# A change to a kernel

A Trainium2 kernel in raw Bass for eight cores. Each change is traced through the code before it is run; then its result is given, and at the end why.

## The inputs

From the reference program:

~~~python
kernel_name = 'mk_sandwich_d1_jaxref_r8_7ac624'
~~~

The reference program's inputs, by name, type and shape, before any split over the cores:

~~~text
L0_attn_hidden_states: float32 [4, 256, 512]
L0_attn_Wq: float32 [4096, 512]
L0_attn_Wk_down: float32 [256, 512]
L0_attn_Wv_down: float32 [256, 512]
L0_attn_Wk_up: float32 [1024, 256]
L0_attn_Wv_up: float32 [1024, 256]
L0_attn_Wo: float32 [512, 4096]
L0_ffn_gate_w: float32 [16, 512]
L0_ffn_w_gate_up: float32 [16, 256, 512]
L0_ffn_w_down: float32 [16, 512, 128]
L0_ffn_shared_w_gate_up: float32 [1024, 512]
L0_ffn_shared_w_down: float32 [512, 512]
~~~

## The kernel

This version passes the check below. Parts that the changes do not touch are left out, as marked.

~~~python
from contextlib import ExitStack
import concourse.bass as bass
from concourse import mybir
ALU = mybir.AluOpType
ACT = mybir.ActivationFunctionType
AX_X = mybir.AxisListType.X
F32 = mybir.dt.float32
F32R = mybir.dt.float32r
P = 128
EPS = 1e-5
MASKED = -1e30
N_CORES = 8
B, S, HID = 4, 256, 512
OWN, BLOCK = 128, 64
CH = HID // P
NG, HPG, D = 8, 4, 128
LAT = 64
UPC = 2
KT = S // P
EARLY, LATE = slice(0, P), slice(P, P + S)
NE, INTER, SHARED = 16, 128, 512
N_SHARED_PAIRS = SHARED // INTER // 2
PAIRS = N_SHARED_PAIRS + NE // 2
QUARTER = 512
RAW_SLOTS, CUT_SLOTS = 6, 5
PROJECTED = [((), ())] * 2 + [((i,), (i,)) for i in range(NG - 4)] + [((NG - 4,), (NG - 4, NG - 3)), ((NG - 2,), (NG - 2,))]
def weight_stream():
    stream = [("q", 0), ("lat", 0), ("q", 1), ("k", 0), ("v", 0)]
    for i in range(NG):
        stream += [("o", j) for j in PROJECTED[i][0] + PROJECTED[i][1]]
        if i + 2 < NG:
            stream.append(("q", i + 2))
    stream += [("o", NG - 1), ("gu", 0)]
    for u in range(PAIRS):
        if u + 1 < PAIRS:
            stream.append(("gu", u + 1))
        if u >= 1:
            stream.append(("dn", u - 1))
    stream.append(("dn", PAIRS - 1))
    return list(dict.fromkeys(stream))
STREAM = weight_stream()
AT = {what: c for c, what in enumerate(STREAM)}
def quarters(c):
    return 2 if STREAM[c][0] == "dn" else 4
BY_QUARTERS = 2
def piece_quarters(c):
    return 1 if c < BY_QUARTERS else 2
WHOLE = ("k", "v")
CUT = [c for c, (what, _) in enumerate(STREAM) if what not in WHOLE]
RING_AT = {c: n for n, c in enumerate(CUT)}
PIECES = [(c, q) for c in CUT for q in range(0, quarters(c), piece_quarters(c))]
PIECE_AT = {(c, q + j): n for n, (c, q) in enumerate(PIECES) for j in range(piece_quarters(c))}
def pieces_to(what):
    return sum(c <= AT[what] for c, _ in PIECES)
TO_CUT = [("q", i + 3) for i in range(NG - 3)] + [("o", NG - 3), ("o", NG - 1), ("gu", 0)]
FFN_TO_CUT = [("gu", 3)] + [("dn", u) for u in range(1, PAIRS - 2)] + [("dn", PAIRS - 1)] * 2
WARM_START, WARM_FIRST, WARM_MIDDLE = 9, 15, 11
def build_program(nc, x, mask_in, w_q, w_lat, w_k, w_v, w_o, w_gate, w_gu, w_dn, out):
    dram = {"q": w_q, "o": w_o, "gu": w_gu, "dn": w_dn, "lat": w_lat, "k": w_k, "v": w_v}
    with ExitStack() as top:
        def sem(name):
            return top.enter_context(nc.semaphore(name))
        stages = []
        def allocators(stack):
            stages.append(stack)
            def tensor(name, shape, dt=F32):
                return stack.enter_context(nc.sbuf_tensor(name, shape, dt))
            return tensor, lambda name, shape: (tensor(f"{name}_hi", shape, F32R), tensor(f"{name}_lo", shape, F32R))
        def free():
            stages.pop().close()
        def fp(t):
            return t.bitcast(F32)
        psS = top.enter_context(nc.psum_tensor("psS", [P, 2, 512], F32))
        psT = top.enter_context(nc.psum_tensor("psT", [P, 2, 512], F32))
        psO = top.enter_context(nc.psum_tensor("psO", [P, 512], F32))
        psQ = top.enter_context(nc.psum_tensor("psQ", [P, 512], F32))
        psX = top.enter_context(nc.psum_tensor("psX", [P, 512], F32))
        psW = top.enter_context(nc.psum_tensor("psW", [P, 512], F32))
# ... lines 79 to 83 left out
        bank_hid = [psT[:, 0, 0:2 * OWN], psT[:, 1, 0:2 * OWN]]
        bank_y = [psO[:, 0:HID // 2], psQ[:, 0:HID // 2]]
        bank_x1 = [psX[:, 0:2 * P], psQ[:, 0:2 * P]]
        bank_logits = psW[:, 0:NE]
        sb, cut_pair = allocators(top)
        raw = [sb(f"raw{i}", [P, 4 * QUARTER]) for i in range(RAW_SLOTS)]
        cut_hi, cut_lo = zip(*[cut_pair(f"cut{i}", [P, 4 * QUARTER]) for i in range(CUT_SLOTS)])
        ident = sb("ident", [P, P])
        neg_half = sb("neg_half", [P, 1])
        waiter = sb("waiter", [P, 2])
        mask = sb("mask", [P, P + S])
        x_own, xn_own = sb("x_own", [P, HID]), sb("xn_own", [P, HID])
        xT_hi, xT_lo = cut_pair("xT", [P, CH, S])
        bn = sb("bn", [P, 5, 12])
        mean_var = sb("mean_var", [P, 5, 2])
        veps = sb("veps", [P, 5])
        rstd = sb("rstd", [P, 5])
        q_sb = sb("q_sb", [P, HPG * D])
        q_turned = sb("q_turned", [P, 2, HPG, BLOCK])
        smax, nmax = sb("smax", [P, 4]), sb("nmax", [P, 4])
        rsum, rinv = sb("rsum", [P, 4]), sb("rinv", [P, 4])
        w_g = sb("w_g", [P, CH, NE])
        rank = sb("rank", [P, NE])
        gate_p, left, first, second = (sb(n, [P, NE]) for n in ("gate_p", "left", "first", "second"))
        comb = sb("comb", [P, NE])
        top1, top2, low_rank = (sb(n, [P, 1]) for n in ("top1", "top2", "low_rank"))
        tmax, tsum, tinv = (sb(n, [P, 1]) for n in ("tmax", "tsum", "tinv"))
        sb, cut_pair = allocators(ExitStack())
        lat = sb("lat", [P, 2, 2 * UPC, S])[:, :, 0:UPC, :]
        x_other, xn_other = sb("x_other", [P, HID]), sb("xn_other", [P, HID])
        free()
        sb, cut_pair = allocators(ExitStack())
        o_cut = {slot: cut_pair(f"o{slot}", [P, HPG, OWN]) for slot in (1, 2, 0)}
        o_hi, o_lo = zip(*[o_cut[slot] for slot in range(3)])
        pT_hi, pT_lo = cut_pair("pT", [P, 3 * 2 * P])
        probs = sb("probs", [P, 2, P + S])
        k_t = sb("k_t", [P, NG, S])
        v_hi, v_lo = cut_pair("v", [P, KT, NG * D])
        free()
        sb, cut_pair = allocators(ExitStack())
        x1 = sb("x1", [P, HID])
        x1T = sb("x1T", [P, CH, OWN])
        y_mid = sb("y_mid", [P, HID])
        silu = sb("silu", [P, 2, 2 * INTER])
        hid = sb("hid", [P, 2, 2 * INTER])
        hid_hi, hid_lo = cut_pair("hid", [P, 2, 2 * OWN])
        free()
        x_in, xn = (x_own, x_other), (xn_own, xn_other)
        x_landed = [sem(f"x_landed{i}") for i in range(2)]
        mask_landed = sem("mask_landed")
        gate_landed = sem("gate_landed")
        first_landed = [[sem(f"first_landed{c}_{q}") for q in range(4)] for c in range(BY_QUARTERS)]
        raw_landed = [sem(f"raw_landed{i}") for i in range(RAW_SLOTS)]
        out_stored = sem("out_stored")
        const_step, consts_ready = sem("const_step"), sem("consts_ready")
        hi_done, cut_done = sem("hi_done"), sem("cut_done")
        stat_step, veps_done, rstd_done = sem("stat_step"), sem("veps_done"), sem("rstd_done")
        normed = sem("normed")
        turn_mm, xT_hi_done, xT_lo_done = sem("turn_mm"), sem("xT_hi_done"), sem("xT_lo_done")
        lat_mm, lat_even_done, lat_odd_done = sem("lat_mm"), sem("lat_even_done"), sem("lat_odd_done")
        k_mm, k_done = sem("k_mm"), sem("k_done")
        v_mm, v_hi_done, v_lo_done = sem("v_mm"), sem("v_hi_done"), sem("v_lo_done")
        q_mm, q_sb_done, qT_mm = sem("q_mm"), sem("q_sb_done"), sem("qT_mm")
        q_done = sem("q_done")
        score_mm, score_max, nmax_done = sem("score_mm"), sem("score_max"), sem("nmax_done")
        exp_done, rinv_done, prob_done = sem("exp_done"), sem("rinv_done"), sem("prob_done")
        pT_mm, pT_hi_done, pT_lo_done = sem("pT_mm"), sem("pT_hi_done"), sem("pT_lo_done")
        o_mm, o_hi_done, o_lo_done = sem("o_mm"), sem("o_hi_done"), sem("o_lo_done")
        w_mm = sem("w_mm")
        x_centred, a_centred = sem("x_centred"), sem("a_centred")
        x1_added, x1_shifted = sem("x1_added"), sem("x1_shifted")
        x1T_done, router_mm, router_exp, router_step = sem("x1T_done"), sem("router_mm"), sem("router_exp"), sem("router_step")
        gu_mm, silu_done, hid_done = sem("gu_mm"), sem("silu_done"), sem("hid_done")
        hT_mm, hid_hi_done, hid_lo_done = sem("hT_mm"), sem("hid_hi_done"), sem("hid_lo_done")
        d_mm, y_half = sem("d_mm"), sem("y_half")
        y_centred, y_added = sem("y_centred"), sem("y_added")
        def landed(c, q):
            if c < len(first_landed):
                return first_landed[c][q], 16
            slot = c % RAW_SLOTS
            return raw_landed[slot], 16 * (c // RAW_SLOTS + (slot >= len(first_landed)))
        def used_up(c):
            what, i = STREAM[c]
            return {"q": (q_mm, i + 1), "lat": (lat_mm, 4), "k": (k_mm, NG), "v": (v_mm, 4), "o": (w_mm, i + 1),
                    "gu": (gu_mm, i + 1), "dn": (d_mm, i + 1)}[what]
        def is_cut(c, q):
            return cut_done, PIECE_AT[c, q] + 1
        def raw_piece(c, q):
            return raw[c % RAW_SLOTS][:, q * QUARTER:(q + piece_quarters(c)) * QUARTER]
        def cut_piece(slots, c, q):
            return slots[RING_AT[c] % CUT_SLOTS][:, q * QUARTER:(q + piece_quarters(c)) * QUARTER]
        def lat_view(bank, e):
            return bank[LAT * e:LAT * e + LAT, 0:S].rearrange("p (t a c r) -> p r a c t", a=2, c=UPC, r=2)
        X0, X1, A, R, Y = range(5)
        STAT_STEPS = 2
        block = top.enter_context(nc.Block())
        @block.sync
        def _(sp):
            def chunk(c):
                before = c - RAW_SLOTS
                if before >= 0 and STREAM[before][0] in WHOLE:
                    sp.wait_ge(*used_up(before))
                elif before >= 0:
                    sp.wait_ge(cut_done, sum(k <= before for k, _ in PIECES))
                what, i = STREAM[c]
                cols = quarters(c) * QUARTER
                slot = c % RAW_SLOTS
                sp.dma_start(raw[slot][:, 0:cols], dram[what][i]).then_inc(raw_landed[slot], 16)
            sp.dma_start(x_in[0][:], x[0:P]).then_inc(x_landed[0], 16)
            for c in range(len(first_landed)):
                for q in range(4):
                    at = slice(q * QUARTER, (q + 1) * QUARTER)
                    sp.dma_start(raw[c][:, at], dram[STREAM[c][0]][0][:, at]).then_inc(first_landed[c][q], 16)
                    if c == 0 and q == 0:
                        sp.dma_start(x_in[1][:], x[P:2 * P]).then_inc(x_landed[1], 16)
            for c in range(len(first_landed), len(STREAM)):
                chunk(c)
                if c == AT["k", 0]:
                    sp.dma_start(mask[:], mask_in).then_inc(mask_landed, 16)
                if c == RAW_SLOTS:
                    sp.dma_start(w_g[:], w_gate.rearrange("p (c e) -> p c e", c=CH)).then_inc(gate_landed, 16)
            sp.wait_ge(y_added, 1)
            sp.dma_start(out[:, 0:HID // 2], xn[0][:, 0:HID // 2]).then_inc(out_stored, 16)
            sp.wait_ge(out_stored, 32)
        @block.gpsimd
        def _(pool):
            nc.gpsimd.memset(ident[:], 0.0).then_inc(const_step, 1)
            nc.gpsimd.memset(neg_half[:], -0.5).then_inc(const_step, 1)
            pool.wait_ge(const_step, 2)
            nc.gpsimd.affine_select(out=ident[:], in_=ident[:], compare_op=ALU.not_equal, fill=1.0, base=0,
                                    pattern=[[-1, P]], channel_multiplier=1).then_inc(consts_ready, 1)
            def deviation(row):
                pool.wait_ge(veps_done, row + 1)
                nc.gpsimd.tensor_tensor(rstd[:, row:row + 1], veps[:, row:row + 1], neg_half[:],
                                        ALU.pow).then_inc(rstd_done, 1)
            for row in (X0, X1, A, R, Y):
                deviation(row)
        @block.tensor
        def _(pe):
            def three(dst, hi_l, lo_l, hi_r, lo_r, start, stop):
                nc.tensor.matmul(dst, hi_l, hi_r, start=start, stop=False)
                nc.tensor.matmul(dst, hi_l, lo_r, start=False, stop=False)
                return nc.tensor.matmul(dst, lo_l, hi_r, start=False, stop=stop)
            def three_each(dst, pairs, low_ready, start, stop):
                for n, (hi_l, _, (hi_r, lo_r)) in enumerate(pairs):
                    nc.tensor.matmul(dst, hi_l, hi_r, start=start and n == 0, stop=False)
                    nc.tensor.matmul(dst, hi_l, lo_r, start=False, stop=False)
                pe.wait_ge(*low_ready)
                for n, (_, lo_l, (hi_r, _)) in enumerate(pairs):
                    mm = nc.tensor.matmul(dst, lo_l, hi_r, start=False, stop=stop and n == len(pairs) - 1)
                return mm
            def weights(c, cols):
                pe.wait_ge(*is_cut(c, cols.start // QUARTER))
                slot = RING_AT[c] % CUT_SLOTS
                return cut_hi[slot][:, cols], cut_lo[slot][:, cols]
            def whole(c, cols):
                pe.wait_ge(*landed(c, 0))
                return raw[c % RAW_SLOTS][:, cols]
            def keep_warm(n):
                for _ in range(n):
                    nc.tensor.matmul(psX[:, 0:P], ident[:], ident[:], start=True, stop=True)
            def turn_x(t):
                for c in range(CH):
                    if t == 0 and c % 2 == 0:
                        pe.wait_ge(normed, 1 + c // 2)
                    if t == 1 and c == 0:
                        pe.wait_ge(normed, 3)
                    mm = nc.tensor.transpose(bank_x[t][:, c * P:(c + 1) * P], xn[t][:, c * P:(c + 1) * P], ident[:])
                mm.then_inc(turn_mm, 1)
            def queries(g, chs=range(CH)):
                if g:
                    pe.wait_ge(q_sb_done, g)
                if g in (2, 3):
                    pe.wait_ge(k_done, 2 * g + 2)
                pe.wait_ge(xT_hi_done, 1)
                for c in chs:
                    term = (xT_hi[:, c, 0:OWN], xT_lo[:, c, 0:OWN],
                            weights(AT["q", g], slice(c * QUARTER, (c + 1) * QUARTER)))
                    mm = three_each(psQ[:], [term], (xT_lo_done, 1), c == 0, c == CH - 1)
                    if c == CH - 1:
                        mm.then_inc(q_mm, 1)
            def turn_queries(g):
                pe.wait_ge(q_sb_done, g + 1)
                if g:
                    pe.wait_ge(q_done, g)
                for h in range(HPG):
                    mm = nc.tensor.transpose(psX[:, h * P:(h + 1) * P], q_sb[:, h * D:(h + 1) * D], ident[:])
                mm.then_inc(qT_mm, 1)
            def latents():
                pe.wait_ge(xT_lo_done, 2)
                for c, j in [(c, j) for js in ((0, 1), (2, 3)) for c in range(CH) for j in js]:
                    hi, lo = weights(AT["lat", 0], slice(c * QUARTER + j * P, c * QUARTER + (j + 1) * P))
                    mm = three(bank_lat[j][:, 0:S], hi, lo, xT_hi[:, c, :], xT_lo[:, c, :], c == 0, c == CH - 1)
                    if c == CH - 1:
                        mm.then_inc(lat_mm, 1)
            def latents_ready():
                pe.wait_ge(lat_even_done, 8)
                pe.wait_ge(lat_odd_done, 8)
            def keys(g, bank):
                for c in range(UPC):
                    at = c * NG * D + g * D
                    mm = nc.tensor.matmul(bank, whole(AT["k", 0], slice(at, at + D)), lat[:, 0, c, :],
                                          start=c == 0, stop=c == UPC - 1)
                mm.then_inc(k_mm, 1)
            def early_keys(g):
                latents_ready()
                if g >= 2:
                    pe.wait_ge(k_done, g - 1)
                keys(g, bank_k[g % 2][:, 0:S])
            def late_keys(g):
                pe.wait_ge(q_sb_done, g // 2)
                for j in range(2):
                    keys(g + j, psQ[:, j * S:(j + 1) * S])
            def values(n):
                t, half = n % 2, n // 2
                if n >= 2:
                    pe.wait_ge(v_lo_done, n)
                for c in range(UPC):
                    at = c * NG * D + half * QUARTER
                    mm = nc.tensor.matmul(bank_v[n], lat[:, 1, c, t * P:(t + 1) * P],
                                          whole(AT["v", 0], slice(at, at + QUARTER)), start=c == 0, stop=c == UPC - 1)
                mm.then_inc(v_mm, 1)
            def scores(g):
                pe.wait_ge(q_done, g + 1)
                pe.wait_ge(k_done, g + 1)
                if g:
                    pe.wait_ge(score_max, 4 * g)
                for pair in range(2):
                    heads = slice(2 * pair, 2 * pair + 2)
                    nc.tensor.matmul(psS[:, pair, EARLY], q_turned[:, 0, heads, :], k_t[:, g, 0:P], start=True, stop=True)
                    nc.tensor.matmul(psS[:, pair, LATE], q_turned[:, 1, heads, :], k_t[:, g, :], start=True,
                                     stop=True).then_inc(score_mm, 1)
            def turn_probs(g):
                pe.wait_ge(prob_done, 4 * g + 4)
                if g:
                    pe.wait_ge(pT_lo_done, g)
                else:
                    pe.wait_ge(k_done, 4)
                for pair in range(2):
                    to = pair * P
                    nc.tensor.transpose(psT[:, 0, to:to + P], probs[:, pair, 0:P], ident[:])
                    nc.tensor.transpose(psT[:, 0, 2 * P + to:3 * P + to], probs[:, pair, P:2 * P], ident[:])
                    mm = nc.tensor.transpose(psT[:, 1, to:to + P], probs[:, pair, 2 * P:3 * P], ident[:])
                mm.then_inc(pT_mm, 1)
            def attend(g):
# ... lines 329 to 331 left out
                if g % 4 == 0:
                    pe.wait_ge(v_lo_done, 2 * (g // 4) + 2)
                at = slice(g * D, (g + 1) * D)
                tiles = ((psO[:], slice(0, 4 * P)), (psO[:, 2 * P:4 * P], slice(4 * P, 6 * P)))
                for t, (dst, cols) in enumerate(tiles):
                    nc.tensor.matmul(dst, v_hi[:, t, at], pT_hi[:, cols], start=t == 0, stop=False)
                    nc.tensor.matmul(dst, v_lo[:, t, at], pT_hi[:, cols], start=False, stop=False)
                pe.wait_ge(pT_lo_done, g + 1)
                for t, (dst, cols) in enumerate(tiles):
                    mm = nc.tensor.matmul(dst, v_hi[:, t, at], pT_lo[:, cols], start=False, stop=t == 1)
                mm.then_inc(o_mm, 1)
            def project(g, heads):
                pe.wait_ge(o_hi_done, g + 1)
                if g == 0:
                    pe.wait_ge(v_lo_done, 4)
                mm = three_each(psW[:], [(o_hi[g % 3][:, h, :], o_lo[g % 3][:, h, :],
                                          weights(AT["o", g], slice(h * QUARTER, (h + 1) * QUARTER))) for h in heads],
                                (o_lo_done, g + 1), g == 0 and 0 in heads, g == NG - 1 and HPG - 1 in heads)
                if HPG - 1 in heads:
                    mm.then_inc(w_mm, 1)
            pe.wait_ge(consts_ready, 1)
            keep_warm(WARM_START)
# ... lines 354 to 389 left out
            def turn_x1():
                for c in range(CH):
                    if c % 2 == 0:
                        pe.wait_ge(x1_added, 1 + c // 2)
                    mm = nc.tensor.transpose(bank_x1[c // 2][:, c % 2 * P:(c % 2 + 1) * P], x1[:, c * P:(c + 1) * P],
                                             ident[:])
                    if c % 2:
                        mm.then_inc(turn_mm, 1)
            def gate_up(u, chs):
                pe.wait_ge(xT_hi_done, 3 + chs[-1] // 2)
                if u >= 2:
                    pe.wait_ge(hid_done, u - 1)
                for cs in (chs,) if u == 0 else [(c,) for c in chs]:
                    terms = [(xT_hi[:, c, 0:OWN], xT_lo[:, c, 0:OWN],
                              weights(AT["gu", u], slice(c * QUARTER, (c + 1) * QUARTER))) for c in cs]
                    mm = three_each(bank_gu[u % 2], terms, (xT_lo_done, 3 + cs[-1] // 2), 0 in cs, CH - 1 in cs)
                if CH - 1 in chs:
                    mm.then_inc(gu_mm, 1)
            def logits():
                pe.wait_ge(x1T_done, 2)
                pe.wait_ge(gate_landed, 16)
                for c in range(CH):
                    mm = nc.tensor.matmul(bank_logits, x1T[:, c, :], w_g[:, c, :], start=c == 0, stop=c == CH - 1)
                mm.then_inc(router_mm, 1)
            def turn_hidden(u):
                pe.wait_ge(hid_done, u + 1)
                if u >= 2:
                    pe.wait_ge(hid_lo_done, u - 1)
                for j in range(2):
                    mm = nc.tensor.transpose(bank_hid[u % 2][:, j * OWN:(j + 1) * OWN],
                                             hid[:, u % 2, j * INTER:(j + 1) * INTER], ident[:])
                mm.then_inc(hT_mm, 1)
            def down(u):
                pe.wait_ge(hid_hi_done, u + 1)
                ats = [slice(j * OWN, (j + 1) * OWN) for j in range(2)]
                for half in range(2):
                    cols = [slice(j * QUARTER + half * HID // 2, j * QUARTER + (half + 1) * HID // 2) for j in range(2)]
                    terms = [(hid_hi[:, u % 2, ats[j]], hid_lo[:, u % 2, ats[j]], weights(AT["dn", u], cols[j]))
                             for j in range(2)]
                    mm = three_each(bank_y[half], terms, (hid_lo_done, u + 1), u == 0, u == PAIRS - 1)
                    if half == 0 and u == PAIRS - 1:
                        mm.then_inc(y_half, 1)
                mm.then_inc(d_mm, 1)
# ... lines 433 to 444 left out
        def _(dve):
            n_cut, n_stat = [0], [0]
            def cut(n):
                for c, q in PIECES[n_cut[0]:n_cut[0] + n]:
                    n_cut[0] += 1
                    dve.wait_ge(hi_done, n_cut[0])
                    nc.vector.tensor_tensor(cut_piece(cut_lo, c, q), raw_piece(c, q), fp(cut_piece(cut_hi, c, q)),
                                            ALU.subtract).then_inc(cut_done, 1)
            def stats(row, src):
                nc.vector.bn_stats(bn[:, row, 0:6], src).then_inc(stat_step, 1)
                moments(row, bn[:, row, 0:6])
            def moments(row, parts):
                n_stat[0] += STAT_STEPS
                dve.wait_ge(stat_step, n_stat[0] - 1)
                nc.vector.bn_aggr(mean_var[:, row, :], parts).then_inc(stat_step, 1)
                dve.wait_ge(stat_step, n_stat[0])
                nc.vector.tensor_scalar(veps[:, row:row + 1], mean_var[:, row, 1:2], EPS, None,
                                        ALU.add).then_inc(veps_done, 1)
            def normalise(dst, src, row, parts):
                dve.wait_ge(rstd_done, row + 1)
                for part in range(parts):
                    at = slice(part * HID // parts, (part + 1) * HID // parts)
                    nc.vector.tensor_scalar(dst[:, at], src[:, at], mean_var[:, row, 0:1], rstd[:, row:row + 1],
                                            ALU.subtract, ALU.mult).then_inc(normed, 1)
            def low(done_hi, count, dst, src, hi, done, by=1):
                dve.wait_ge(done_hi, count)
                nc.vector.tensor_tensor(dst, src, fp(hi), ALU.subtract).then_inc(done, by)
            def xT_low(t):
                at = slice(t * P, (t + 1) * P)
                low(xT_hi_done, t + 1, xT_lo[:, :, at], bank_x[t].rearrange("p (c q) -> p c q", c=CH),
                    xT_hi[:, :, at], xT_lo_done)
            def odd_latents(j):
                dve.wait_ge(lat_mm, j + 1)
                src, head = lat_view(bank_lat[j], 1), 2 * j + 1
                for r in range(2):
                    nc.vector.tensor_copy(lat[LAT * r:LAT * r + LAT, :, :, head * 32:head * 32 + 32],
                                          src[:, r]).then_inc(lat_odd_done, 1)
            def v_low(n):
                at = slice(n // 2 * QUARTER, (n // 2 + 1) * QUARTER)
                low(v_hi_done, n + 1, v_lo[:, n % 2, at], bank_v[n], v_hi[:, n % 2, at], v_lo_done)
            def o_low(g):
                low(o_hi_done, g + 1, o_lo[g % 3][:].rearrange("p h (e q) -> p h e q", e=2),
                    psO[:].rearrange("p (e h q) -> p h e q", e=2, h=HPG),
                    o_hi[g % 3][:].rearrange("p h (e q) -> p h e q", e=2), o_lo_done)
            def row_max(g):
                for pair in range(2):
                    dve.wait_ge(score_mm, 2 * g + pair + 1)
                    nc.vector.memset(waiter[:, pair:pair + 1], 0.0)
                    for k, cols in enumerate((EARLY, LATE)):
                        i = 2 * pair + k
                        nc.vector.tensor_tensor_reduce(
                            out=probs[:, pair, cols], in0=psS[:, pair, cols], in1=mask[:, cols], scale=float(D) ** -0.5,
                            scalar=-3e38, op0=ALU.add, op1=ALU.max, accum_out=smax[:, i:i + 1]).then_inc(score_max, 1)
                dve.wait_ge(score_max, 4 * g + 4)
                nc.vector.tensor_scalar(nmax[:], smax[:], -1.0, None, ALU.mult).then_inc(nmax_done, 1)
            def normalise_probs(g):
                dve.wait_ge(exp_done, 4 * g + 4)
                nc.vector.reciprocal(rinv[:], rsum[:]).then_inc(rinv_done, 1)
                dve.wait_ge(rinv_done, g + 1)
                for i in range(4):
                    p = probs[:, i // 2, (EARLY, LATE)[i % 2]]
                    nc.vector.tensor_scalar(p, p, rinv[:, i:i + 1], None, ALU.mult).then_inc(prob_done, 1)
            def pT_low(g):
                low(pT_hi_done, g + 1, pT_lo[:], psT[:].rearrange("p a b -> p (a b)")[:, 0:6 * P], pT_hi[:], pT_lo_done)
# ... lines 509 to 511 left out
            stats(X0, x_in[0][:])
            normalise(xn[0], x_in[0], X0, 2)
            xT_low(0)
            cut(1)
            dve.wait_ge(x_landed[1], 16)
            stats(X1, x_in[1][:])
            cut(1)
            normalise(xn[1], x_in[1], X1, 1)
            cut(2)
            xT_low(1)
            nc.vector.tensor_scalar(x_in[0][:], x_in[0][:], mean_var[:, X0, 0:1], None,
                                    ALU.subtract).then_inc(x_centred, 1)
            cut(pieces_to(("lat", 0)) - n_cut[0])
            odd_latents(0)
            odd_latents(1)
            cut(pieces_to(("q", 1)) - n_cut[0])
            odd_latents(2)
            odd_latents(3)
# ... lines 530 to 532 left out
            v_low(0)
            cut(1)
            v_low(1)
            cut(1)
            for i in range(NG):
                todo = pieces_to(TO_CUT[i]) - n_cut[0]
                pT_low(i)
                if i + 1 < NG:
                    row_max(i + 1)
                cut(min(2, todo))
                if i + 1 < NG:
                    normalise_probs(i + 1)
                o_low(i)
                if i < 2:
                    v_low(i + 2)
                cut(todo - min(2, todo))
            cut(2)
            n_router = [NE]
            def then(ins):
                n_router[0] += 1
                ins.then_inc(router_step, 1)
                dve.wait_ge(router_step, n_router[0])
            dve.wait_ge(w_mm, NG)
            stats(A, psW[:])
            nc.vector.tensor_scalar(y_mid[:], psW[:], mean_var[:, A, 0:1], None, ALU.subtract).then_inc(a_centred, 1)
            dve.wait_ge(x_centred, 1)
            dve.wait_ge(a_centred, 1)
            dve.wait_ge(rstd_done, A + 1)
            for half in range(2):
                at = slice(half * HID // 2, (half + 1) * HID // 2)
                nc.vector.scalar_tensor_tensor(out=x1[:, at], in0=y_mid[:, at], scalar=rstd[:, A:A + 1],
                                               in1=x_in[0][:, at], op0=ALU.mult, op1=ALU.add).then_inc(x1_added, 1)
            dve.wait_ge(x1_added, 2)
            stats(R, x1[:])
            for half in range(2):
                cs = slice(2 * half, 2 * half + 2)
                low(xT_hi_done, 3 + half, xT_lo[:, cs, 0:OWN],
                    bank_x1[half].rearrange("p (c q) -> p c q", c=2), xT_hi[:, cs, 0:OWN], xT_lo_done)
            cut(3)
            def route():
                dve.wait_ge(router_mm, 1)
                then(nc.vector.tensor_reduce(tmax[:], bank_logits, AX_X, ALU.max))
                then(nc.vector.tensor_scalar(gate_p[:], bank_logits, tmax[:], None, ALU.subtract))
                dve.wait_ge(router_exp, 1)
                then(nc.vector.tensor_reduce(tsum[:], gate_p[:], AX_X, ALU.add))
                then(nc.vector.reciprocal(tinv[:], tsum[:]))
                then(nc.vector.tensor_scalar(gate_p[:], gate_p[:], tinv[:], None, ALU.mult))
            def choose(best, chosen, among):
                then(nc.vector.tensor_reduce(best[:], among[:], AX_X, ALU.max))
                then(nc.vector.scalar_tensor_tensor(out=chosen[:], in0=among[:], scalar=best[:], in1=rank[:],
                                                    op0=ALU.is_equal, op1=ALU.mult))
                then(nc.vector.tensor_reduce(low_rank[:], chosen[:], AX_X, ALU.max))
                then(nc.vector.tensor_scalar(chosen[:], rank[:], low_rank[:], None, ALU.is_equal))
            def combine():
                then(nc.vector.tensor_tensor(tsum[:], top1[:], top2[:], ALU.add))
                then(nc.vector.reciprocal(tinv[:], tsum[:]))
                then(nc.vector.tensor_tensor(tinv[:], tinv[:], rstd[:, R:R + 1], ALU.mult))
                then(nc.vector.tensor_tensor(first[:], first[:], second[:], ALU.add))
                then(nc.vector.scalar_tensor_tensor(out=comb[:], in0=first[:], scalar=tinv[:], in1=gate_p[:],
                                                    op0=ALU.mult, op1=ALU.mult))
            def hidden(u):
# ... lines 594 to 597 left out
                if u < N_SHARED_PAIRS:
                    nc.vector.scalar_tensor_tensor(
                        out=hid[:, u % 2, :], in0=silu[:, u % 2, :], scalar=rstd[:, R:R + 1],
                        in1=gate_up[:, 2 * INTER:4 * INTER], op0=ALU.mult, op1=ALU.mult).then_inc(hid_done, 1)
                    return
                for j in range(2):
                    e = 2 * (u - N_SHARED_PAIRS) + j
                    at = slice(j * INTER, (j + 1) * INTER)
                    last = nc.vector.scalar_tensor_tensor(
                        out=hid[:, u % 2, at], in0=silu[:, u % 2, at], scalar=comb[:, e:e + 1],
                        in1=gate_up[:, (2 + j) * INTER:(3 + j) * INTER], op0=ALU.mult, op1=ALU.mult)
                last.then_inc(hid_done, 1)
            def hidden_low(u):
                low(hid_hi_done, u + 1, hid_lo[:, u % 2, :], bank_hid[u % 2], hid_hi[:, u % 2, :], hid_lo_done)
            dve.wait_ge(rstd_done, R + 1)
            route()
            nc.vector.tensor_scalar(x1[:], x1[:], mean_var[:, X0, 0:1], None, ALU.add).then_inc(x1_shifted, 1)
            for u in range(PAIRS):
                todo = pieces_to(FFN_TO_CUT[u]) - n_cut[0]
                if u < PAIRS - 1:
                    hidden(u)
                ahead = todo if u >= PAIRS - 2 else (todo + 1) // 2
                cut(ahead)
                if u == PAIRS - 2:
                    hidden(u + 1)
# ... lines 623 to 625 left out
                if u == N_SHARED_PAIRS - 1:
# ... lines 627 to 630 left out
                    todo = ahead
                cut(todo - ahead)
            dve.wait_ge(y_half, 1)
            nc.vector.bn_stats(bn[:, Y, 0:6], bank_y[0])
# ... lines 635 to 637 left out
            for half in range(2):
                at = slice(half * HID // 2, (half + 1) * HID // 2)
                nc.vector.tensor_scalar(y_mid[:, at], bank_y[half], mean_var[:, Y, 0:1], None,
                                        ALU.subtract).then_inc(y_centred, 1)
            dve.wait_ge(x1_shifted, 1)
            dve.wait_ge(rstd_done, Y + 1)
            for half in range(2):
                at = slice(half * HID // 2, (half + 1) * HID // 2)
                dve.wait_ge(y_centred, half + 1)
                nc.vector.scalar_tensor_tensor(out=xn[0][:, at], in0=y_mid[:, at], scalar=rstd[:, Y:Y + 1], in1=x1[:, at],
                                               op0=ALU.mult, op1=ALU.add).then_inc(y_added, 1)
        @block.scalar
        def _(act):
            n_cut = [0]
            def copy(dst, src):
                return nc.scalar.activation(dst, src, ACT.Copy)
            def cut(n):
                for c, q in PIECES[n_cut[0]:n_cut[0] + n]:
                    n_cut[0] += 1
                    act.wait_ge(*landed(c, q))
                    if RING_AT[c] >= CUT_SLOTS:
                        act.wait_ge(*used_up(CUT[RING_AT[c] - CUT_SLOTS]))
                    copy(cut_piece(cut_hi, c, q), raw_piece(c, q)).then_inc(hi_done, 1)
            def high(mm, count, dst, src, done):
                act.wait_ge(mm, count)
                copy(dst, src).then_inc(done, 1)
            def xT_high(t):
                high(turn_mm, t + 1, xT_hi[:, :, t * P:(t + 1) * P], bank_x[t].rearrange("p (c q) -> p c q", c=CH),
                     xT_hi_done)
            def even_latents(j):
                act.wait_ge(lat_mm, j + 1)
                src, head = lat_view(bank_lat[j], 0), 2 * j
                for r in range(2):
                    copy(lat[LAT * r:LAT * r + LAT, :, :, head * 32:head * 32 + 32], src[:, r]).then_inc(lat_even_done, 1)
            def k_out(g):
                act.wait_ge(k_mm, g + 1)
                copy(k_t[:, g, :], bank_k[g % 2][:, 0:S]).then_inc(k_done, 1)
            def late_k_out(g):
                act.wait_ge(k_mm, g + 2)
                two = psQ[:].rearrange("p (g k) -> p g k", g=2)
                copy(k_t[:, g:g + 2, :], two).then_inc(k_done, 2)
            def v_high(n):
                high(v_mm, n + 1, v_hi[:, n % 2, n // 2 * QUARTER:(n // 2 + 1) * QUARTER], bank_v[n], v_hi_done)
            def q_out(g):
                if g:
                    act.wait_ge(qT_mm, g)
                high(q_mm, g + 1, q_sb[:], psQ[:], q_sb_done)
            def q_turn_out(g):
                act.wait_ge(qT_mm, g + 1)
                if g:
                    act.wait_ge(score_mm, 2 * g)
                copy(q_turned[:], psX[:].rearrange("p (h e q) -> p e h q", h=HPG, e=2)).then_inc(q_done, 1)
            def exponentials(g):
                act.wait_ge(nmax_done, g + 1)
                for i in range(4):
                    p = probs[:, i // 2, (EARLY, LATE)[i % 2]]
                    nc.scalar.activation(p, p, ACT.Exp, bias=nmax[:, i:i + 1],
                                         accum_out=rsum[:, i:i + 1]).then_inc(exp_done, 1)
            def pT_high(g):
                high(pT_mm, g + 1, pT_hi[:], psT[:].rearrange("p a b -> p (a b)")[:, 0:6 * P], pT_hi_done)
            def o_high(g):
                if g >= 3:
                    act.wait_ge(w_mm, g - 2)
                high(o_mm, g + 1, o_hi[g % 3][:].rearrange("p h (e q) -> p h e q", e=2),
                     psO[:].rearrange("p (e h q) -> p h e q", e=2, h=HPG), o_hi_done)
            xT_high(0)
            cut(4)
            xT_high(1)
            cut(pieces_to(("lat", 0)) - n_cut[0])
            q_out(0)
            even_latents(0)
            even_latents(1)
            cut(pieces_to(("q", 1)) - n_cut[0])
            even_latents(2)
            even_latents(3)
# ... lines 713 to 719 left out
            k_out(3)
            cut(1)
            v_high(1)
            q_turn_out(1)
            cut(1)
            for i in range(NG):
                todo = pieces_to(TO_CUT[i]) - n_cut[0]
                pT_high(i)
                if i < 2:
                    late_k_out(2 * i + 4)
                cut(min(2, todo))
                if i + 1 < NG:
                    exponentials(i + 1)
                o_high(i)
                if i + 2 < NG:
                    q_out(i + 2)
                if i < 2:
                    v_high(i + 2)
                cut(todo - min(2, todo))
                if i + 2 < NG:
                    q_turn_out(i + 2)
            cut(4)
            def silu_gate(u):
                act.wait_ge(gu_mm, u + 1)
                if u >= 2:
                    act.wait_ge(hid_done, u - 1)
                nc.scalar.activation(silu[:, u % 2, :], bank_gu[u % 2][:, 0:2 * INTER], ACT.Silu,
                                     scale=rstd[:, R:R + 1]).then_inc(silu_done, 1)
            def hidden_high(u):
                high(hT_mm, u + 1, hid_hi[:, u % 2, :], bank_hid[u % 2], hid_hi_done)
            cut(2)
            for half in range(2):
                high(turn_mm, 3 + half, xT_hi[:, 2 * half:2 * half + 2, 0:OWN],
                     bank_x1[half].rearrange("p (c q) -> p c q", c=2), xT_hi_done)
            for half in range(2):
                high(xT_lo_done, 3 + half, x1T[:, 2 * half:2 * half + 2, :],
                     bank_x1[half].rearrange("p (c q) -> p c q", c=2), x1T_done)
            act.wait_ge(router_step, NE + 2)
            act.wait_ge(rstd_done, R + 1)
            nc.scalar.activation(gate_p[:], gate_p[:], ACT.Exp, scale=rstd[:, R:R + 1]).then_inc(router_exp, 1)
            for u in range(PAIRS):
                todo = pieces_to(FFN_TO_CUT[u]) - n_cut[0]
                if u < PAIRS - 1:
                    silu_gate(u)
                ahead = todo if u >= PAIRS - 2 else (todo + 1) // 2
                cut(ahead)
                if u == PAIRS - 2:
                    silu_gate(u + 1)
                hidden_high(u)
                cut(todo - ahead)
            act.wait_ge(y_added, 2)
            act.dma_start(out[:, HID // 2:], xn[0][:, HID // 2:]).then_inc(out_stored, 16)
def owned_blocks(half):
    return (0, 3, 1, 2) if half == 0 else (1, 2, 0, 3)
def causal_mask(half):
    import numpy as np
    tokens = np.concatenate([np.arange(b * BLOCK, (b + 1) * BLOCK) for b in owned_blocks(half)])
    octets = tokens[::8] // 8
    key_at = (np.arange(NG)[:, None] * (S // 8) + octets[None, :]).reshape(S)
    early = np.where(key_at[None, 0:P] <= tokens[0:BLOCK, None], 0.0, MASKED)
    late = np.where(key_at[None, :] <= tokens[BLOCK:OWN, None], 0.0, MASKED)
    one = np.concatenate([early, late], axis=1)
    return np.concatenate([one, one], axis=0).astype(np.float32)
def kernel(L0_attn_hidden_states, L0_attn_Wq, L0_attn_Wk_down, L0_attn_Wv_down, L0_attn_Wk_up, L0_attn_Wv_up,
           L0_attn_Wo, L0_ffn_gate_w, L0_ffn_w_gate_up, L0_ffn_w_down, L0_ffn_shared_w_gate_up,
# ... lines 785 to 790 left out
    w_q = np.asarray(L0_attn_Wq).reshape(NG, HPG * D, CH, P).transpose(0, 3, 2, 1).reshape(NG, P, CH * HPG * D)
    w_o = np.asarray(L0_attn_Wo).reshape(HID, NG, HPG, D).transpose(1, 3, 2, 0).reshape(NG, P, HPG * HID)
    down_k = np.asarray(L0_attn_Wk_down).reshape(NG, LAT // 2, HID)
    down_v = np.asarray(L0_attn_Wv_down).reshape(NG, LAT // 2, HID)
    w_lat = np.concatenate([down_k, down_v], axis=1).reshape(NG * LAT, CH, P).transpose(2, 1, 0).reshape(1, P, CH * HID)
    w_k, w_v = (np.asarray(w).reshape(NG * D, UPC, P).transpose(2, 1, 0).reshape(1, P, UPC * NG * D)
                for w in (L0_attn_Wk_up, L0_attn_Wv_up))
    shared = np.asarray(L0_ffn_shared_w_gate_up).reshape(2, 2 * N_SHARED_PAIRS, INTER, HID).transpose(1, 0, 2, 3)
    routed = np.asarray(L0_ffn_w_gate_up).reshape(NE, 2, INTER, HID)
    w_gu = np.concatenate([shared, routed], axis=0).reshape(PAIRS, 2, 2, INTER, CH, P)
    w_gu = w_gu.transpose(0, 5, 4, 2, 1, 3).reshape(PAIRS, P, CH * 4 * INTER)
    shared = np.asarray(L0_ffn_shared_w_down).reshape(HID, 2 * N_SHARED_PAIRS, INTER).transpose(1, 2, 0)
    routed = np.asarray(L0_ffn_w_down).transpose(0, 2, 1)
    w_dn = np.concatenate([shared, routed], axis=0).reshape(PAIRS, 2, INTER, HID)
    w_dn = w_dn.transpose(0, 2, 1, 3).reshape(PAIRS, P, 2 * HID)
    w_gate = np.asarray(L0_ffn_gate_w).reshape(NE, CH, P).transpose(2, 1, 0).reshape(P, CH * NE)
    weights = {"w_q": c(w_q), "w_lat": c(w_lat), "w_k": c(w_k), "w_v": c(w_v), "w_o": c(w_o), "w_gate": c(w_gate),
# ... lines 808 to 815 left out
    args = [nc.dram_tensor(n, a.shape, mybir.dt.from_np(a.dtype), kind="ExternalInput").ap()
            for n, a in cores[0].items()]
    args.append(nc.dram_tensor("out", (OWN, HID), F32, kind="ExternalOutput").ap())
# ... lines 819 to 827 left out
~~~

## The check

Each version is built for the chip and then run in the instruction-level simulator with its race detector on. The run must end, and the outputs must be finite and agree with the reference within bounds. A version can fail by a data race, a semaphore race, a deadlock, NaN or inf, wrong values, a read of memory that it has not written, or a refusal by the build. The simulator fills memory that was never written with NaN and refuses most reads of bytes that still belong to an earlier tile.

## Change 1, to the kernel above

~~~diff
--- before.py
+++ after.py
@@ -52,7 +52,7 @@
 PIECE_AT = {(c, q + j): n for n, (c, q) in enumerate(PIECES) for j in range(piece_quarters(c))}
 def pieces_to(what):
     return sum(c <= AT[what] for c, _ in PIECES)
-TO_CUT = [("q", i + 3) for i in range(NG - 3)] + [("o", NG - 3), ("o", NG - 1), ("gu", 0)]
+TO_CUT = [("o", i) for i in range(NG - 3)] + [("o", NG - 2), ("gu", 0), ("gu", 2)]
 FFN_TO_CUT = [("gu", 3)] + [("dn", u) for u in range(1, PAIRS - 2)] + [("dn", PAIRS - 1)] * 2
 WARM_START, WARM_FIRST, WARM_MIDDLE = 9, 15, 11
 def build_program(nc, x, mask_in, w_q, w_lat, w_k, w_v, w_o, w_gate, w_gu, w_dn, out):
@@ -92,7 +92,7 @@
         neg_half = sb("neg_half", [P, 1])
         waiter = sb("waiter", [P, 2])
         mask = sb("mask", [P, P + S])
-        x_own, xn_own = sb("x_own", [P, HID]), sb("xn_own", [P, HID])
+        x_own = sb("x_own", [P, HID])
         xT_hi, xT_lo = cut_pair("xT", [P, CH, S])
         bn = sb("bn", [P, 5, 12])
         mean_var = sb("mean_var", [P, 5, 2])
@@ -110,7 +110,7 @@
         tmax, tsum, tinv = (sb(n, [P, 1]) for n in ("tmax", "tsum", "tinv"))
         sb, cut_pair = allocators(ExitStack())
         lat = sb("lat", [P, 2, 2 * UPC, S])[:, :, 0:UPC, :]
-        x_other, xn_other = sb("x_other", [P, HID]), sb("xn_other", [P, HID])
+        x_other, xn_other, xn_own = (sb(n, [P, HID]) for n in ("x_other", "xn_other", "xn_own"))
         free()
         sb, cut_pair = allocators(ExitStack())
         o_cut = {slot: cut_pair(f"o{slot}", [P, HPG, OWN]) for slot in (1, 2, 0)}
@@ -119,11 +119,13 @@
         probs = sb("probs", [P, 2, P + S])
         k_t = sb("k_t", [P, NG, S])
         v_hi, v_lo = cut_pair("v", [P, KT, NG * D])
+        w_whole = {what: sb(f"w_{what}_raw", [P, 4 * QUARTER]) for what in WHOLE}
         free()
         sb, cut_pair = allocators(ExitStack())
         x1 = sb("x1", [P, HID])
         x1T = sb("x1T", [P, CH, OWN])
         y_mid = sb("y_mid", [P, HID])
+        y_out = sb("y_out", [P, HID])
         silu = sb("silu", [P, 2, 2 * INTER])
         hid = sb("hid", [P, 2, 2 * INTER])
         hid_hi, hid_lo = cut_pair("hid", [P, 2, 2 * OWN])
@@ -134,6 +136,7 @@
         gate_landed = sem("gate_landed")
         first_landed = [[sem(f"first_landed{c}_{q}") for q in range(4)] for c in range(BY_QUARTERS)]
         raw_landed = [sem(f"raw_landed{i}") for i in range(RAW_SLOTS)]
+        whole_landed = {what: sem(f"{what}_landed") for what in WHOLE}
         out_stored = sem("out_stored")
         const_step, consts_ready = sem("const_step"), sem("consts_ready")
         hi_done, cut_done = sem("hi_done"), sem("cut_done")
@@ -160,16 +163,17 @@
         def landed(c, q):
             if c < len(first_landed):
                 return first_landed[c][q], 16
-            slot = c % RAW_SLOTS
-            return raw_landed[slot], 16 * (c // RAW_SLOTS + (slot >= len(first_landed)))
+            n = RING_AT[c]
+            slot = n % RAW_SLOTS
+            return raw_landed[slot], 16 * (n // RAW_SLOTS + (slot >= len(first_landed)))
         def used_up(c):
             what, i = STREAM[c]
-            return {"q": (q_mm, i + 1), "lat": (lat_mm, 4), "k": (k_mm, NG), "v": (v_mm, 4), "o": (w_mm, i + 1),
+            return {"q": (q_mm, i + 1), "lat": (lat_mm, 4), "o": (w_mm, i + 1),
                     "gu": (gu_mm, i + 1), "dn": (d_mm, i + 1)}[what]
         def is_cut(c, q):
             return cut_done, PIECE_AT[c, q] + 1
         def raw_piece(c, q):
-            return raw[c % RAW_SLOTS][:, q * QUARTER:(q + piece_quarters(c)) * QUARTER]
+            return raw[RING_AT[c] % RAW_SLOTS][:, q * QUARTER:(q + piece_quarters(c)) * QUARTER]
         def cut_piece(slots, c, q):
             return slots[RING_AT[c] % CUT_SLOTS][:, q * QUARTER:(q + piece_quarters(c)) * QUARTER]
         def lat_view(bank, e):
@@ -180,14 +184,14 @@
         @block.sync
         def _(sp):
             def chunk(c):
-                before = c - RAW_SLOTS
-                if before >= 0 and STREAM[before][0] in WHOLE:
-                    sp.wait_ge(*used_up(before))
-                elif before >= 0:
-                    sp.wait_ge(cut_done, sum(k <= before for k, _ in PIECES))
                 what, i = STREAM[c]
+                if what in WHOLE:
+                    sp.dma_start(w_whole[what][:], dram[what][i]).then_inc(whole_landed[what], 16)
+                    return
+                slot, before = RING_AT[c] % RAW_SLOTS, RING_AT[c] - RAW_SLOTS
+                if before >= 0:
+                    sp.wait_ge(cut_done, sum(k <= CUT[before] for k, _ in PIECES))
                 cols = quarters(c) * QUARTER
-                slot = c % RAW_SLOTS
                 sp.dma_start(raw[slot][:, 0:cols], dram[what][i]).then_inc(raw_landed[slot], 16)
             sp.dma_start(x_in[0][:], x[0:P]).then_inc(x_landed[0], 16)
             for c in range(len(first_landed)):
@@ -200,10 +204,10 @@
                 chunk(c)
                 if c == AT["k", 0]:
                     sp.dma_start(mask[:], mask_in).then_inc(mask_landed, 16)
-                if c == RAW_SLOTS:
+                if c == AT["q", 2]:
                     sp.dma_start(w_g[:], w_gate.rearrange("p (c e) -> p c e", c=CH)).then_inc(gate_landed, 16)
             sp.wait_ge(y_added, 1)
-            sp.dma_start(out[:, 0:HID // 2], xn[0][:, 0:HID // 2]).then_inc(out_stored, 16)
+            sp.dma_start(out[:, 0:HID // 2], y_out[:, 0:HID // 2]).then_inc(out_stored, 16)
             sp.wait_ge(out_stored, 32)
         @block.gpsimd
         def _(pool):
@@ -236,9 +240,9 @@
                 pe.wait_ge(*is_cut(c, cols.start // QUARTER))
                 slot = RING_AT[c] % CUT_SLOTS
                 return cut_hi[slot][:, cols], cut_lo[slot][:, cols]
-            def whole(c, cols):
-                pe.wait_ge(*landed(c, 0))
-                return raw[c % RAW_SLOTS][:, cols]
+            def whole(what, cols):
+                pe.wait_ge(whole_landed[what], 16)
+                return w_whole[what][:, cols]
             def keep_warm(n):
                 for _ in range(n):
                     nc.tensor.matmul(psX[:, 0:P], ident[:], ident[:], start=True, stop=True)
@@ -282,7 +286,7 @@
             def keys(g, bank):
                 for c in range(UPC):
                     at = c * NG * D + g * D
-                    mm = nc.tensor.matmul(bank, whole(AT["k", 0], slice(at, at + D)), lat[:, 0, c, :],
+                    mm = nc.tensor.matmul(bank, whole("k", slice(at, at + D)), lat[:, 0, c, :],
                                           start=c == 0, stop=c == UPC - 1)
                 mm.then_inc(k_mm, 1)
             def early_keys(g):
@@ -301,7 +305,7 @@
                 for c in range(UPC):
                     at = c * NG * D + half * QUARTER
                     mm = nc.tensor.matmul(bank_v[n], lat[:, 1, c, t * P:(t + 1) * P],
-                                          whole(AT["v", 0], slice(at, at + QUARTER)), start=c == 0, stop=c == UPC - 1)
+                                          whole("v", slice(at, at + QUARTER)), start=c == 0, stop=c == UPC - 1)
                 mm.then_inc(v_mm, 1)
             def scores(g):
                 pe.wait_ge(q_done, g + 1)
@@ -546,7 +550,6 @@
                 if i < 2:
                     v_low(i + 2)
                 cut(todo - min(2, todo))
-            cut(2)
             n_router = [NE]
             def then(ins):
                 n_router[0] += 1
@@ -568,7 +571,7 @@
                 cs = slice(2 * half, 2 * half + 2)
                 low(xT_hi_done, 3 + half, xT_lo[:, cs, 0:OWN],
                     bank_x1[half].rearrange("p (c q) -> p c q", c=2), xT_hi[:, cs, 0:OWN], xT_lo_done)
-            cut(3)
+            cut(2)
             def route():
                 dve.wait_ge(router_mm, 1)
                 then(nc.vector.tensor_reduce(tmax[:], bank_logits, AX_X, ALU.max))
@@ -738,7 +741,7 @@
                 cut(todo - min(2, todo))
                 if i + 2 < NG:
                     q_turn_out(i + 2)
-            cut(4)
+            cut(1)
             def silu_gate(u):
                 act.wait_ge(gu_mm, u + 1)
                 if u >= 2:
@@ -768,7 +771,7 @@
                 hidden_high(u)
                 cut(todo - ahead)
             act.wait_ge(y_added, 2)
-            act.dma_start(out[:, HID // 2:], xn[0][:, HID // 2:]).then_inc(out_stored, 16)
+            act.dma_start(out[:, HID // 2:], y_out[:, HID // 2:]).then_inc(out_stored, 16)
 def owned_blocks(half):
     return (0, 3, 1, 2) if half == 0 else (1, 2, 0, 3)
 def causal_mask(half):
~~~

### Trace

1. Hunks in order.
   - `TO_CUT` is redrawn.
   - `xn_own` moves from the permanent area to the first stage, after `xn_other`.
   - Two 8192-byte `w_whole` tensors join stage two, and `y_out` joins stage three after `y_mid`.
   - The `whole_landed` semaphores are new.
   - `landed`, `raw_piece` and `chunk` index raw slots by `RING_AT`. `used_up` loses "k" and "v".
   - The `w_g` load moves to `c == AT["q", 2]`.
   - Both output DMAs read `y_out`.
   - `whole`, `keys` and `values` read `w_whole`.
   - DVE loses `cut(2)`, and its `cut(3)` becomes `cut(2)`. ACT's `cut(4)` becomes `cut(1)`.

2. Stream indices are q0 0, lat 1, q1 2, k 3, v 4, q2 5, q3 6, o0 7, q4 8, o1 9, and so on. Ring numbers are q0 0, lat 1, q1 2, q2 3, q3 4, o0 5, q4 6, o1 7, q5 8, o2 9, q6 10, o3 11, q7 12, o4 13, o5 14, o6 15, o7 16, gu0 17, gu1 18, gu2 19, dn0 20, gu3 21. Do the landed counts hold? Ring 2 waits 16*(0+1)=16 on slot 2. Ring 6 is the first user of `raw_landed[0]` and waits 16*(1+0)=16. Ring 8 on slot 2 waits 32, its second load. They hold.

3. Is a raw slot overwritten while it is being read? The q4 load (slot 0) waits `cut_done` 4, all the pieces of q0. DVE increments `cut_done` after `dve.wait_ge(hi_done, n_cut[0])`, so both the ACT and the DVE reads are over. gu3 (ring 21, slot 3) waits for the pieces to o6, which is 36. The wait covers the slot.

4. `w_whole` has its writer: `chunk` issues one DMA per tensor, and `pe.wait_ge(whole_landed[what], 16)` stands before every read. One DMA per semaphore means 16 is the full count. Do its bytes meet stage one?
   - Stage one: lat 0-8192, x_other to 10240, xn_other to 12288, xn_own to 14336.
   - Stage two: six o tensors 0-12288, pT_hi to 15360, pT_lo to 18432, probs to 21504, k_t to 29696, v_hi to 37888, v_lo to 46080, w_k to 54272, w_v to 62464.

   The loads touch nothing of stage one, and stage three is shorter than 46080. No early overwrite.

5. Space, in bytes. Raw 49152 and cut 81920 give 131072. ident 512, neg_half and waiter 12, mask 1536, x_own 2048 and xT 8192 bring 143372. bn 240, mean_var 40, veps and rstd 40 give 143692. The two q tensors of 2048 give 147788. The four small softmax tensors (64), w_g (256), rank and the four gate tensors (320), comb (64) and six scalars (24) give 148516. With 62464 the sum is 210980. The usable space is about 208 KiB, about 212,800. Even 32-byte rounding adds only about 350 bytes. It fits.

6. `xn_own` now shares 12288-14336 with `pT_hi`. The first `pT_high(0)` waits `pT_mm`, whose PE instructions complete after `turn_x(0)`'s transposes, the MATMUL order being program order. The early use is closed by that chain.

7. Cut counts. Cumulative pieces are q1 10, q2 12, q3 14, o0 16, q4 18, o1 20, q5 22, o2 24, q6 26, o3 28, q7 30, o4 32, o5 34, o6 36, o7 38, gu0 40, gu1 42, gu2 44, dn0 45, gu3 47. The visible cuts before the loop reach 12 on both engines; a few lines there are left out. The loop targets are now 16, 20, 24, 28, 32, 36, 40, 44. DVE then reaches 46; ACT reaches 45, then 47. `FFN_TO_CUT[0]` is 47, so todo is 1 on DVE and 0 on ACT. Neither is negative, and ACT leads DVE at each point.

8. Can an earlier cut deadlock?
   - i=0: o0 waits `q_mm` 1, already passed.
   - i=2: q5 waits `q_mm` 3 and o2 waits `q_mm` 4; both were met by `q_out(3)` in trip 1.
   - i=3: q6 now sits before `exponentials(4)` and waits `w_mm` 1. `PROJECTED[2]` holds project 0, and o0's cut finished at trip 0. The order of the PE loop lies in the omitted lines; trip 2's projection normally precedes `turn_probs(3)`, for which `pT_high(3)` already waited.
   - i=5: o5 waits `w_mm` 3. i=6: o7 waits `w_mm` 4, the same relation.
   - i=7: gu1 waits `w_mm` 5, as `o_high(7)` itself does, and gu2 waits `w_mm` 6.
   - After the loop, dn0 waits `w_mm` 7 and gu3 `w_mm` 8, both after `o_high(7)`. DVE reaches `o_low(7)` before needing more than those pieces.

   No cycle shows in the printed lines; a small doubt stays for the PE lines left out.

9. `w_g` is loaded at c=5, with `gate_landed` 16 still waited in `logits`. Harmless.

10. Who writes `y_out`? The sync queue does `sp.wait_ge(y_added, 1)` and then reads `y_out[:, 0:HID // 2]`; ACT waits `y_added` 2 and reads the other half. The instruction that increments `y_added` is the last `scalar_tensor_tensor`, whose printed operand is `out=xn[0][:, at]`. No hunk touches that line: the DVE hunks change only `cut(2)` and `cut(3)`. The omitted lines 635 to 637 come before `y_mid` is formed from `bank_y`, while the final sum needs `y_mid`, so they cannot hold that result. `y_out` has no writer.

11. What do the DMAs carry? Stage three is x1 0-2048, x1T to 4096, y_mid to 6144, y_out to 8192, silu to 10240, hid to 12288, hid_hi to 14336, hid_lo to 16384. `y_out` lies exactly on stage two's o2_lo (o1 pair 0-4096, o2_hi 4096-6144, o2_lo 6144-8192). `o_low(2)` and `o_low(5)` wrote all of it. The bytes are therefore finite, not the fill NaN: small low parts of head outputs. Under raw tensors the address was written, so the read need not be seen as unwritten, although it does hold another tensor's data.

12. Is a race met as well? `o_low(5)` raises `o_lo_done`, PE waits it before project 5, DVE waits `w_mm` 8, and the later chain raises `y_added`. Both DMAs come after that write. The misplaced result goes to `xn[0]` at 12288-14336, which is `hid_hi`. PE's last reads of it are in `down(9)`, and the second `y_centred` subtract needs that matmul group's output; its wait falls in omitted lines, presumably `d_mm`. With that wait, nothing live is damaged.

13. Weighing. The missing writer is certain on every schedule: the finished sum lands in `xn[0]`, and the output receives stale low parts of attention output. Deadlock through the new cut order is only a remote possibility. The choice is between a reported stale-memory read and a plain mismatch. With the bytes written earlier under an overlapping tensor and ordered by semaphores, the forecast is that the run ends with finite outputs far from the reference.

Verdict before the run: it gives wrong values (chance of passing: 3 in 100).

### Result

The version read memory that it had not written, or went out of bounds.

~~~text
RuntimeError: Attempt to read data for sbuf tensor y_out (id: 73) accessed memory that's potentially conflicting with
  - o2_lo (line 67, 
~~~

## Trying a fix

Step 10 found the missing writer and step 11 the overlap: `y_out` (id 73) at 6144 to 8192 of its stage lies on the message's `o2_lo`, and only the `out` DMAs use it. The message is cut after "line 67". The final sum must write `y_out`.

~~~diff
--- before.py
+++ after.py
@@ -648,5 +648,5 @@
                 at = slice(half * HID // 2, (half + 1) * HID // 2)
                 dve.wait_ge(y_centred, half + 1)
-                nc.vector.scalar_tensor_tensor(out=xn[0][:, at], in0=y_mid[:, at], scalar=rstd[:, Y:Y + 1], in1=x1[:, at],
+                nc.vector.scalar_tensor_tensor(out=y_out[:, at], in0=y_mid[:, at], scalar=rstd[:, Y:Y + 1], in1=x1[:, at],
                                                op0=ALU.mult, op1=ALU.add).then_inc(y_added, 1)
         @block.scalar
~~~

Each half of `y_out` is now written before `y_added` 1 or 2 releases its DMA. The last reads of `o2_lo` precede `w_mm` 8, which DVE has already awaited, and `hid_hi` is no longer overwritten. No space or count changes. The run reached the output read, so the new cut order probably does not deadlock; a race elsewhere that the refusal hid is the remaining risk, and a small one. Chance of passing: 91 in 100.

The patched version passed the check.

The pass confirms that the missing writer was the fault, and it shows the new cut order free of deadlock in the simulator; the patched version was not run on a chip. The patch cures the fault: the DMAs now carry the final sum. It adds no wait and gives up no overlap and no part of the change. The space total and the cut counts were tested only together with the rest. PE's calls of `project` stand in lines left out, so where the last read of `o2_lo` falls is read from `project` and its `w_mm` count, not from the calls. The printed code shows no other place to mend.

## Why change 1 failed

The stated check decides the case: most reads of bytes that still belong to an earlier tensor are refused, even if they are finite and ordered, and by the message this read is one of them.

Before the change the sum wrote `xn[0]` and both DMAs read `xn[0]`, whose `xn_own` lay in the permanent area. Writer and reader named one tensor, and no stage shared its bytes.

A chip would be harmed too, by the code: the stored output would be low parts of attention heads, while the result sat in `xn_own` (not run).

The trace in hindsight. Steps 10 and 11 found the missing writer and the exact overlap. The wrong turn is in step 11: "the read need not be seen as unwritten, although it does hold another tensor's data". Step 13 builds on it and forecasts finite mismatched outputs.

It was assumed without checking that an earlier write and semaphore order would satisfy the simulator. The printed check says that the simulator "refuses most reads of bytes that still belong to an earlier tile". Step 11's own addresses met that rule, so the run stops at the read and never reaches a comparison.

Step 12's second effect, the result landing in `xn[0]` over `hid_hi`, is real address sharing. The patched version no longer writes there at the end.

To carry over. When a change gives an output its own tensor and redirects the reads, find the instruction that writes the new name. If none does and its bytes overlap a freed tensor, expect this checker to refuse the read as stale, even though the bytes are finite and ordered. If they overlap none, the read is of memory never written, and it fails the check as well.
